# A change to a kernel

A Trainium2 kernel in raw Bass. Each change is traced through the code before it is run; then its result is given, and at the end why.

## The inputs

From the reference program:

~~~python
kernel_name = 'mk_xattn_ffn_d1_seqx_r8_c3f5f6'
~~~

The reference program's inputs, by name, type and shape:

~~~text
x: float32 [4, 512, 128]
ctx_1024: float32 [4, 77, 128]
mask_BxS2_bf0: bool [4, 77]
L0_xattn_Wq: float32 [128, 128]
L0_xattn_bq: float32 [128]
L0_xattn_Wk: float32 [128, 128]
L0_xattn_bk: float32 [128]
L0_xattn_Wv: float32 [128, 128]
L0_xattn_bv: float32 [128]
L0_xattn_Wo: float32 [128, 128]
L0_xattn_bo: float32 [128]
L0_ffn_w_r1: float32 [128, 32]
L0_ffn_b_r1: float32 [32]
L0_ffn_w_r2: float32 [32, 8]
L0_ffn_b_r2: float32 [8]
L0_ffn_w_h1: float32 [128, 32]
L0_ffn_b_h1: float32 [32]
L0_ffn_w_h2: float32 [32, 1]
L0_ffn_b_h2: float32 [1]
L0_ffn_expert_w1: float32 [8, 256, 64]
L0_ffn_expert_b1: float32 [8, 64]
L0_ffn_expert_w2: float32 [8, 64, 384]
L0_ffn_expert_b2: float32 [8, 384]
L0_ffn_w_s1: float32 [256, 64]
L0_ffn_b_s1: float32 [64]
L0_ffn_w_s2: float32 [64, 384]
L0_ffn_b_s2: float32 [384]
L0_ffn_shared_weight: float32 []
L0_ffn_w_f1: float32 [128, 256]
L0_ffn_b_f1: float32 [256]
L0_ffn_w_f2: float32 [256, 128]
L0_ffn_b_f2: float32 [128]
L0_ffn_integration_weight: float32 [128]
L0_ffn_mu: float32 [128]
~~~

## The kernel

This version passes the check below. Parts that the changes do not touch are left out, as marked.

~~~python
from contextlib import ExitStack
import numpy as np
import concourse.bass as bass
from concourse import mybir
F32 = mybir.dt.float32
F32R = mybir.dt.float32r
BF16 = mybir.dt.bfloat16
U32 = mybir.dt.uint32
U8 = mybir.dt.uint8
ACT = mybir.ActivationFunctionType
ALU = mybir.AluOpType
AX_X = mybir.AxisListType.X
P = 128
B, S, D = 4, 512, 128
KL = 77
NH, DH = 16, 8
NG = 4
NS = 4
ROWS = 32
ONE_ROW = 3 * DH
NT = S // P
E, H = 8, 64
NK = E * H // P
NB = B
ONE_UNIT = H
LAST = 2 * NB - 1
NEG = -float(2 ** 100)
EPS = 1e-5
DT = 0.1
EXP_LN, GELU_TANH = 6, 10
G_BANKS = 3
MASK_ROUNDED = (3, 5, 7, 8)
POOL_CLEARS = 9
KEYS_CLEARED = 5
# ... lines 35 to 49 left out
PLACES = {
# ... lines 51 to 53 left out
    "S": ((-16.04, None, -15.64, None), 0.75), "mT": ((-3.14, -2.18, None, None), 0),
    "sc": ((-1.83, None, None, None), 1), "exp": ((None, 0, None, None), 1), "pv": ((1.57, None, None, None), 1),
    "ev": ((None, 15.7, 16.99, None), 0), "norm": ((None, None, 17.18, None), 0),
    "o": ((19.11, None, 20.07, None), 0), "o2r": ((None, 20.0, None, None), 0), "o2x": ((None, None, 22.19, None), 0),
    "x2T": ((24.03, 25.17, None, None), 0), "r1": ((25.21, 26.09, None, None), 0),
    "lg": ((27.34, None, 27.87, None), 0), "lge": ((None, 29.66, None, None), 0),
    "lgx": ((None, None, 29.75, 33.39), 0), "bc": ((34.03, 34.63, 35.42, None), 1.21),
}
SETUP = {
    "selmax": ((None, None, -12.24, None), 0), "clear": ((None, None, -61.93, None), 0),
    "vecs": ((-4.61, -1.21, None, None), 0), "prep": ((None, None, -40.09, None), 0),
    "cols": ((-35.68, -33.14, None, None), 0), "ctxT": ((-41.13, -34.9, None, None), 0),
    "kput": ((None, -30.295, None, None), 0.01), "kproj": ((-34.86, -30.31, -30.84, None), 0.01),
    "vproj": ((-17.39, None, -16.97, None), 0), "setup2": ((None, 0.78, 1.31, None), 0),
    "w2split": ((None, None, None, -3.1), 0), "w1split": ((None, None, None, 8.32), 0),
}
FIRST_FFN = {
# ... lines 71 to 75 left out
STEP = 24
FFN_PLACES = {
# ... lines 78 to 88 left out
TAIL = (("h1", "f1a", "f1b"), ("h2", "f2"))
LAST_FFN = {
    ("known", 7, 0): (None, None, None, 192.22), ("sp", 7, 2): (None, 183.61, None, None),
    ("gt", 7, 2): (None, 195.38, None, None), ("mix", 7, 2): (None, None, 194.55, None),
    ("fin", 6, 0): (198.24, None, 194.99, None),
}
ENGINES = ("pe", "act", "dve", "pool")
STAGE_COUNT = {"q": NG, "S": NG * NT, "sc": NH, "exp": NH, "pv": NH, "bc": 4, "kproj": NG, "kput": NG}
def engine_order(engine):
    e = ENGINES.index(engine)
    placed = []
    for table, batches in ((PLACES, B), (SETUP, 1)):
        for stage, (at, pitch) in table.items():
            if at[e] is not None:
                placed += [(at[e] + NH * b + pitch * k, (stage, b, k)) for b in range(batches) for k in range(STAGE_COUNT.get(stage, 1))]
    placed += [(at[e], key) for key, at in FIRST_FFN.items() if at[e] is not None]
    placed.sort(key=lambda item: item[0])
    order = [key for at, key in placed]
    placed = [(STEP * s + at[e], (stage, s, k)) for (stage, k), at in FFN_PLACES.items() if at[e] is not None for s in range(2 * NB)]
    placed += [(at[e], ("known", LAST, 0)) for key, at in LAST_FFN.items() if key[0] == "known" and at[e] is not None]
    placed = [(LAST_FFN[key][e] if key in LAST_FFN else at, key) for at, key in placed]
    placed = [(at, key) for at, key in placed if key not in order and (key[0] != "fin" or key[1] >= NB)]
    placed.sort(key=lambda item: item[0])
    return order + [key for at, key in placed]
def act_steps(stage, i, k):
    if stage == "tail":
        return len(TAIL[k]) * len(parts(i))
    if stage in ("gt", "halves"):
        return 1 if i < NB else 3 if (stage, i, k) == ("gt", LAST, 2) else 2
    return {"ln1r": 2, "cols": 3, "vecs": 2, "ctxT": 1, "kput": 2, "kproj": 1, "setup2": 1, "xT": 1, "q": 1, "mT": 1, "exp": 1, "ev": 1, "o2r": 2,
            "x2T": 1, "r1": 1, "lge": 1, "bc": 1, "w1": NK + 1, "sp": 3}.get(stage, 0)
def dve_steps(stage, i, k):
    if stage == "mix":
        return (4, 3, 8)[k] if i < NB else (5, 4, 10 if i < LAST else 11)[k]
    if stage == "fin":
        return len(parts(i))
    if stage == "tail":
        return 2 * len(parts(i))
    if stage == "bc":
        return k % 2
    return {"ln1": 9, "ln1x": 8, "clear": 13, "prep": 10, "selmax": 1, "kproj": 3, "vproj": NG, "setup2": 10, "q": 1, "S": 1, "ev": 1, "norm": 2,
            "o": 10, "o2x": 8, "lg": 11, "lgx": 4, "round": 1, "mask": 2 * NK}.get(stage, 0)
def pool_steps(stage, i, k):
    if stage == "halves":
        return 1 if i < NB else 2
    return {"xbo": 1, "w1split": 2, "lgx": 4, "w2split": 2, "low": NK if k < 2 else 1, "add": 2, "known": 2}.get(stage, 0)
def max_read(s, k):
    return 1
def parts(s):
    return [slice(0, S)] if s < 2 * NB - 1 else [slice(0, S // 2), slice(S // 2, S)]
class Done:
    def __init__(self, order, steps, total=0):
        self.before, self.steps = {}, steps
        for stage in order:
            self.before[stage] = total
            total += steps(*stage)
    def __call__(self, stage, b, k=0, i=None):
        return self.before[(stage, b, k)] + (self.steps(stage, b, k) if i is None else i)
def bank_jobs(order):
    jobs, used, turn = {}, [0] * G_BANKS, 0
    for stage, b, k in order:
# ... lines 150 to 155 left out
        elif stage in ("cols", "vecs", "ctxT", "kproj", "vproj", "xT", "q", "mT", "S", "o", "x2T", "r1", "lg", "bc"):
# ... lines 157 to 165 left out
def xattn_moe_kernel(nc, x, ctx, mask, Wq, bq, Wk, bk, Wv, bv, Wo, bo, w_r1, b_r1, w_r2, b_r2, w_h1, b_h1,
# ... lines 167 to 170 left out
    act_at, dve_at = Done(order["act"], act_steps), Done(order["dve"], dve_steps)
    pool_at = Done(order["pool"], pool_steps, POOL_CLEARS + 1)
    with ExitStack() as stack:
        def sb(name, shape, dt=F32):
            return stack.enter_context(nc.sbuf_tensor(name, shape, dt))
        def sem(name):
            return stack.enter_context(nc.semaphore(name))
# ... lines 178 to 180 left out
        ones = sb("ones", [P, P])
# ... lines 182 to 186 left out
        rs = sb("rs", [P, 2, 5, NT])
        xn = sb("xn", [P, 2, NT, D])
        xnT = sb("xnT", [P, 2, S])
        taken = sb("taken", [P, 2, S], F32R)
        qs = sb("qs", [P, 2, NG, S], F32R)
        KB = sb("KB", [P, B, NG, NS, KL], F32R)
        VB = sb("VB", [P, B, NS, NG, ROWS])
        OB = sb("OB", [P, NG, ROWS])
        ctx_tok = sb("ctx_tok", [P, B, D])
        ctxT = sb("ctxT", [P, B * KL])
        bv_row = sb("bv_row", [KL, D])
        mask_words = sb("mask_words", [1, B * KL // 4], U32)
        mask_row = sb("mask_row", [1, B * KL])
        sel_mask = sb("sel_mask", [1, NS, ROWS])
        qk_rows = sb("qk_rows", [2 * NG, NS, DH])
        qk_arr = sb("qk_arr", [2 * NG, NS, ROWS])
        qk_cols = sb("qk_cols", [P, 2, NG])
        qk_taken = sb("qk_taken", [P, 2, NG])
        W_att = sb("W_att", [P, 4, D])
        Wq_sb, Wk_sb, Wv_sb, Wo_sb = (W_att[:, i, :] for i in range(4))
        WqA = sb("WqA", [P, NG, NS, ROWS])
        WkA = sb("WkA", [P, NG, NS, ROWS])
        sel_max = sb("sel_max", [P, NH, KL], F32R)
        m_tok = sb("m_tok", [P, 2, NT, P])
        mT = sb("mT", [P, 2, S], F32R)
        PT = sb("PT", [P, 3, S])
        rden = sb("rden", [P, S])
        oT = sb("oT", [P, 2, S])
        w_r1_sb = sb("w_r1_sb", [P, D // 4])
        w_r2_sb = sb("w_r2_sb", [D // 4, E])
        br2_row = sb("br2_row", [P, E])
        hr = sb("hr", [D // 4, S])
# ... lines 219 to 225 left out
        vec_rows = sb("vec_rows", [V_END, P])
        cols = sb("cols", [P, V_END])
# ... lines 228 to 235 left out
        b2_s = sb("b2_s", [P, 3 * D], BF16)
        wf1_sb = sb("wf1_sb", [P, 2 * D])
        wf2_sb = sb("wf2_sb", [P, 2, D])
        wh1_sb = sb("wh1_sb", [P, P])
        wh2_col = sb("wh2_col", [P, 1])
        wh2_sb = sb("wh2_sb", [P, P])
        xT = sb("xT", [P, NB, S])
        Wb = sb("Wb", [P, 2, NB, S])
        Ib = sb("Ib", [P, 2, NB, S], BF16)
        OH = sb("OH", [P, 2, NB, S], BF16)
        hid = sb("hid", [P, NK + 1, S])
        w2_in = hid[:].rearrange("p j s -> p (j s)")[:, 0:(NK + 1) * 3 * D].rearrange("p (j o) -> p j o", o=3 * D)
# ... lines 248 to 250 left out
        b2_rep = staged[0:3 * E, 3 * S:3 * S + 3 * D]
        shared_hi = sb("shared_hi", [P, S], F32R)
        keys_split = Wb[:].rearrange("p u b s -> p (u b s)")[:, 0:2 * B * KL].rearrange("p (i b k) -> p i b k", i=2, b=B)
        mask_hi = qs[:].rearrange("p u g s -> p (u g) s")
        mask_lo = KB[:].rearrange("p b g j k -> p (b g j k)")[:, 0:2 * NK * S].rearrange("p (u s) -> p u s", s=S)
        shared_lo = taken[:, 0, :]
        vT = VB[:].rearrange("p b j g r -> p b (j g r)")
        flat = [t[:].rearrange("p u t d -> p u (t d)") for t in (xn, m_tok)]
        st_b, st_g = [flat[0][:, 0, :], xnT[:, 1, :]], [flat[1][:, u, :] for u in range(2)]
        st_a = [t[:].rearrange("p g j r -> p (g j r)") for t in (WqA, WkA)]
        acc_g, acc_a = oT[:, 0, :], xnT[:, 0, :]
        nerr, tmp = ctx_tok[:].rearrange("p b d -> p (b d)"), W_att[:].rearrange("p w d -> p (w d)")
        x_hi, x_lo = (sel_max[:].rearrange("p h k -> p (h k)")[:, i * S:(i + 1) * S] for i in range(2))
        v_hi, v_lo = taken[:, 1, :], mT[:, 0, :]
        xnext, hh = oT[:, 1, :], flat[0][:, 1, :]
        fh = diag_w[:].rearrange("p u t d -> p u (t d)")
        th, rf, zf = rden, PT[:, 0, :], PT[:, 1, :]
        bank = [stack.enter_context(nc.psum_tensor(f"bank{i}", [P, 512], F32)) for i in range(8)]
        G = bank[0:3]
        ST = bank[3:6]
        NUM, DEN = bank[6], bank[7]
        CT = [[bank[3], bank[4], bank[5]], [bank[6], bank[7], bank[2]]]
        const_in, vec_in, attw_in, ctx_in, proj_in, ffnw_in = (
            sem(n) for n in ("const_in", "vec_in", "attw_in", "ctx_in", "proj_in", "ffnw_in"))
        x_in = [sem(f"x_in{b}") for b in range(B)]
        out_done = sem("out_done")
        act_done, dve_done, pool_done = sem("act_done"), sem("dve_done"), sem("pool_done")
        bank_full = [sem(f"bank_full{i}") for i in range(G_BANKS)]
        scores_full, pv_done, stream_full = sem("scores_full"), sem("pv_done"), sem("stream_full")
        block = stack.enter_context(nc.Block())
        N_VEC, N_ATT, N_CTX, N_PROJ, N_FFN = 9, 5, 1, 5, 19
        def chunks(s):
            return 2 if s < NB else 3
        def chunk_order(s, k):
            return [0, 2, 1] if (s, k) == (LAST, 2) else [0, 1, 2][:chunks(s)] if k < 2 else [1, 2, 0] if s >= NB else [1, 0]
        def chunk_no(s, k, q):
            if k == 2 and q < chunks(s):
                q = chunk_order(s, k).index(q)
            return sum(3 * chunks(i) for i in range(s)) + k * chunks(s) + q
# ... lines 290 to 303 left out
        before = {}
# ... lines 305 to 309 left out
        def await_product(eng, key):
            i, n = jobs[key]
            eng.wait_ge(bank_full[i], n + 1)
            return G[i]
        @block.sync
        def _(sp):
            def load(dst, src, signal):
                with nc.allow_non_contiguous_dma(reason="small parameters"):
                    sp.dma_start(dst, src).then_inc(signal, 16)
            def row(v):
                return v.rearrange("(a n) -> a n", a=1)
# ... lines 321 to 324 left out
            load(Wq_sb, Wq, attw_in)
            load(qk_rows[0:NG], bq.rearrange("(j g d) -> g j d", j=NS, g=NG), attw_in)
            load(qk_rows[NG:2 * NG], bk.rearrange("(j g d) -> g j d", j=NS, g=NG), attw_in)
            load(mask_words[:], row(mask), attw_in)
            load(Wv_sb, Wv, proj_in)
            load(bv_row[:], bv.partition_broadcast(KL), proj_in)
            load(Wo_sb, Wo, proj_in)
            load(bo_row[:], bo.partition_broadcast(P), proj_in)
            load(br2_row[:], b_r2.partition_broadcast(P), proj_in)
            load(x_tok[:, 1], x[1].rearrange("(t p) d -> p t d", p=P), x_in[1])
            sp.wait_ge(pool_done, 4)
            load(vec_rows[V_B1:V_B1 + 4, :], e_b1.rearrange("(k e) h -> k (e h)", e=2), vec_in)
            load(vec_rows[V_BS1:V_BS1 + 1, 0:H], row(b_s1), vec_in)
# ... lines 338 to 362 left out
            for b in range(B):
                cut = parts(NB + b)
                for h, part in enumerate(cut):
                    sp.wait_ge(dve_done, dve_at("fin", NB + b, 0, h + 1))
                    tiles = slice(part.start // P, part.stop // P)
                    sp.dma_start(out[b].rearrange("(t p) d -> p t d", p=P)[:, tiles], x_tok[:, b, tiles]).then_inc(out_done, 16)
            sp.wait_ge(out_done, 16 * sum(len(parts(NB + b)) for b in range(B)))
        @block.gpsimd
        def _(pool):
            n = [0]
            def step(ins):
                ins.then_inc(pool_done, 1)
                n[0] += 1
                if n[0] > 1:
                    pool.wait_ge(pool_done, n[0] - 1)
            def clears():
                tiles = [vec_rows[:], w2_in[:, NK], wh1_sb[:], wh2_col[:], KB[:].bitcast(F32), VB[:], m_tok[:], PT[:], b2_s[:]]
                assert len(tiles) == POOL_CLEARS
                for t in tiles:
                    step(pool.memset(t, 0.0))
                pool.wait_ge(const_in, 16)
                step(pool.tensor_copy(ident_bf[:], ident))
            clears()
            for stage, b, k in order["pool"]:
                if stage == "w1split":
                    pool.wait_ge(ffnw_in, 16 * N_FFN)
                    step(pool.tensor_copy(w1_hi[:], w1_in))
                    pool.wait_ge(pool_done, n[0])
                    step(pool.tensor_tensor(w1_lo[:], w1_in, w1_hi[:].bitcast(F32), ALU.subtract))
                elif stage == "halves":
# ... lines 393 to 396 left out
                elif stage == "w2split":
                    pool.wait_ge(ffnw_in, 16 * N_FFN)
                    step(pool.tensor_copy(w2_hi[:], w2_in))
                    pool.wait_ge(pool_done, n[0])
                    step(pool.tensor_tensor(w2_lo[:], w2_in, w2_hi[:].bitcast(F32), ALU.subtract))
                elif stage == "low" and k < 2:
                    if b == 0:
                        pool.wait_ge(scores_full, B * NH)
                    else:
                        pool.wait_ge(stream_full, chunk_no(b - 1, k + 1, chunks(b - 1)))
# ... lines 407 to 414 left out
                elif stage == "known":
                    pool.wait_ge(pool_done, n[0])
                    step(pool.tensor_tensor(acc_g, acc_g, nerr, ALU.mult))
                    step(pool.tensor_tensor(acc_a, acc_a, vT[:, b % NB, :], ALU.mult))
                elif stage == "add":
                    u = (3 * b + k) % 2
                    pool.wait_ge(dve_done, dve_at("mix", b, k))
                    step(pool.tensor_tensor(acc_a, acc_a, st_b[u] if b < NB else st_a[u], ALU.add))
                    step(pool.tensor_tensor(acc_g, acc_g, st_g[u] if b < NB else st_b[u], ALU.add))
                elif stage == "xbo":
                    pool.wait_ge(proj_in, 16 * N_PROJ)
                    pool.wait_ge(dve_done, dve_at("ln1x", b))
                    step(pool.tensor_tensor(x_tok[:, b], x_tok[:, b], bo_row[:].unsqueeze(1).to_broadcast([P, NT, D]), ALU.add))
                elif stage == "lgx":
                    pool.wait_ge(dve_done, dve_at("lgx", b))
                    if b > 0:
                        pool.wait_ge(act_done, act_at("bc", b - 1, 3))
                    eye = ident.unsqueeze(1).to_broadcast([P, NT, P])
                    for slot in range(2):
# ... lines 434 to 438 left out
        def _(pe):
            def open_bank(key):
                if key in before:
                    pe.wait_ge(*read_by(before[key]))
                return G[jobs[key][0]]
            def full(key, last):
                last.then_inc(bank_full[jobs[key][0]], 1)
            def ffn_stage(stage, s, k):
                c, second = s % NB, s >= NB
                if stage == "w1":
                    if s == 0:
                        pe.wait_ge(pool_done, pool_at("w1split", 0))
                    pe.wait_ge(pool_done, pool_at("halves", s))
                    for j in range(NK + 1):
                        t = open_bank((stage, s, j))
# ... lines 454 to 459 left out
                elif stage == "w2":
                    n = 3 * s + k
                    if n == 0:
                        pe.wait_ge(act_done, act_at("exp", B - 1, NH - 1))
                    if n == 1:
                        pe.wait_ge(act_done, act_at("ev", B - 1))
                        pe.wait_ge(dve_done, dve_at("ev", B - 1))
                    if n == 3 * NB + 1:
                        pe.wait_ge(*read_by(last_g2))
# ... lines 469 to 472 left out
                    if k == 0:
                        pe.wait_ge(pool_done, pool_at("low", s, 2))
                    else:
                        pe.wait_ge(dve_done, dve_at("mask", s, k - 1))
# ... lines 477 to 515 left out
            for stage, b, k in order["pe"]:
                if (stage, b, k) in jobs and stage in PLACES | SETUP:
                    t = open_bank((stage, b, k))
                if stage == "cols":
                    pe.wait_ge(dve_done, dve_at("prep", 0))
                    pe.wait_ge(const_in, 16)
                    full((stage, b, k), pe.transpose(t[:, 0:2 * NG], qk_arr[:].rearrange("p j r -> p (j r)"), ident[0:2 * NG, 0:2 * NG]))
                elif stage == "vecs":
                    pe.wait_ge(vec_in, 16 * N_VEC)
                    full((stage, b, k), pe.transpose(t[:, 0:V_END], vec_rows[:], ident[0:V_END, 0:V_END]))
                elif stage == "ctxT":
                    pe.wait_ge(const_in, 16)
                    pe.wait_ge(ctx_in, 16 * N_CTX)
                    for i in range(B):
                        last = pe.transpose(t[:, i * KL:(i + 1) * KL], ctx_tok[0:KL, i, :], ident[0:KL, 0:KL])
                    full((stage, b, k), last)
                elif stage == "kproj":
                    pe.wait_ge(act_done, act_at("ctxT", 0))
                    pe.wait_ge(dve_done, dve_at("prep", 0))
                    pe.matmul(t[:, 0:B * KL], lhsT=WkA[:, k], rhs=ctxT[:], start=True, stop=False)
                    full((stage, b, k), pe.matmul(t[:, 0:B * KL], lhsT=sel_mask[0:1], rhs=mask_row[0:1], start=False, stop=True))
                elif stage == "vproj":
                    pe.wait_ge(proj_in, 16 * N_PROJ)
                    for i in range(B):
                        last = pe.matmul(t[0:KL, i * D:(i + 1) * D], lhsT=ctxT[:, i * KL:(i + 1) * KL], rhs=Wv_sb, start=True, stop=True)
                    full((stage, b, k), last)
                elif stage == "xT":
                    pe.wait_ge(dve_done, dve_at("ln1x", b))
                    for i in range(NT):
                        last = pe.transpose(t[:, i * P:(i + 1) * P], xn[:, 0, i, :], ident)
                    full((stage, b, k), last)
                elif stage == "q":
                    pe.wait_ge(act_done, act_at("xT", b))
                    full((stage, b, k), pe.matmul(t[:], lhsT=WqA[:, k], rhs=xnT[:, b % 2, :], start=True, stop=True))
                elif stage == "S":
                    g, i = k // NT, k % NT
                    if b == 0 and k == 0:
                        pe.wait_ge(dve_done, dve_at("kproj", 0, NG - 1))
                        pe.wait_ge(act_done, act_at("kput", 0, NG - 1))
                    if i == 0:
                        pe.wait_ge(dve_done, dve_at("q", b, g))
# ... lines 557 to 563 left out
                elif stage == "sc":
                    g, j, n = k // NS, k % NS, b * NH + k
                    if k == 0:
                        pe.wait_ge(act_done, act_at("mT", b))
                        pe.wait_ge(dve_done, dve_at("selmax", 0))
                    if n >= 3:
                        pe.wait_ge(act_done, act_at("exp", (n - 3) // NH, (n - 3) % NH))
                    pe.matmul(ST[n % 3][0:KL, :], lhsT=KB[:, b, g, j, :], rhs=qs[:, b % 2, g, :], start=True, stop=False)
                    pe.matmul(ST[n % 3][0:KL, :], lhsT=sel_max[:, NG * j + g, :], rhs=mT[:, b % 2, :],
                              start=False, stop=True).then_inc(scores_full, 1)
                elif stage == "pv":
                    g, j, n = k // NS, k % NS, b * NH + k
                    if b == 0 and k == 0:
                        pe.wait_ge(dve_done, dve_at("vproj", 0))
                    if b > 0 and k == 0:
                        pe.wait_ge(act_done, act_at("ev", b - 1))
                        pe.wait_ge(dve_done, dve_at("ev", b - 1))
                    pe.wait_ge(act_done, act_at("exp", b, k))
                    pe.matmul(NUM[ROWS * j:ROWS * (j + 1), :], lhsT=VB[:, b, j, g, :], rhs=PT[:, n % 3, :],
                              start=(g == 0), stop=(g == NG - 1))
                    pe.matmul(DEN[ROWS * j:ROWS * (j + 1), :], lhsT=OB[:, g, :], rhs=PT[:, n % 3, :],
                              start=(g == 0), stop=(g == NG - 1)).then_inc(pv_done, 1)
                elif stage == "o":
                    pe.wait_ge(dve_done, dve_at("norm", b))
                    for i in range(NT):
                        last = pe.matmul(t[:, i * P:(i + 1) * P], lhsT=oT[:, b % 2, i * P:(i + 1) * P], rhs=Wo_sb, start=True, stop=True)
                    full((stage, b, k), last)
# ... lines 591 to 595 left out
                elif stage == "r1":
                    if b == 0:
                        pe.wait_ge(ffnw_in, 16 * N_FFN)
                    pe.wait_ge(act_done, act_at("x2T", b))
                    full((stage, b, k), pe.matmul(t[0:D // 4, :], lhsT=w_r1_sb[:], rhs=xT[:, b, :], start=True, stop=True))
# ... lines 601 to 605 left out
                elif stage == "bc":
                    pe.wait_ge(pool_done, pool_at("lgx", b, 0, k + 1))
                    if k % 2 == 0:
                        last = pe.matmul(t[:], lhsT=ones[:], rhs=diag_w[:, k // 2], start=True, stop=True)
# ... lines 610 to 615 left out
        def _(act):
            n = [0]
            def step(ins):
                ins.then_inc(act_done, 1)
                n[0] += 1
                if n[0] > 1:
                    act.wait_ge(act_done, n[0] - 1)
            def settle():
                act.wait_ge(act_done, n[0])
            def rstd(r):
                step(act.activation(rs[:, r, 0, :], rs[:, r, 3, :], ACT.Ln))
                settle()
                step(act.activation(rs[:, r, 1, :], rs[:, r, 0, :], ACT.Exp, scale=-0.5))
            loaded = [None]
            def functions(chosen):
                if loaded[0] != chosen:
                    act.add_instruction(mybir.InstLoadActFuncSet(name=nc.get_next_instruction_name(), act_func_set_id=chosen, ins=[], outs=[]))
                    loaded[0] = chosen
# ... lines 634 to 636 left out
            for stage, b, k in order["act"]:
                if stage in needs:
                    functions(needs[stage])
                if stage == "ln1r":
                    act.wait_ge(dve_done, dve_at("ln1", b))
                    rstd(0)
                elif stage == "cols":
# ... lines 644 to 658 left out
                elif stage in ("kproj", "q"):
                    t = await_product(act, (stage, b, k))
                    act.wait_ge(act_done, act_at("cols", 0))
                    use = splits.index((stage, b, k))
                    if use >= 2:
# ... lines 664 to 668 left out
                elif stage == "kput":
                    act.wait_ge(dve_done, dve_at("kproj", 0, k, 1))
                    act.wait_ge(pool_done, KEYS_CLEARED)
                    for j in (0, 1):
                        r = slice(ROWS * j, ROWS * (j + 1))
# ... lines 674 to 677 left out
                        await_product(act, ("q", b - 2, NG - 1))
                    step(act.activation(xnT[:, b % 2, :], t[:], ACT.Copy))
                elif stage == "ev":
                    act.wait_ge(pv_done, NH * (b + 1))
                    if b >= 2:
                        await_product(act, ("o", b - 2, 0))
                    step(act.activation(oT[:, b % 2, :], NUM[:], ACT.Copy))
                elif stage == "mT":
                    t = await_product(act, (stage, b, k))
                    if b >= 2:
                        act.wait_ge(scores_full, NH * (b - 1))
                    step(act.activation(mT[:, b % 2, :], t[:], ACT.Copy, scale=-1.0))
                elif stage == "exp":
                    i = b * NH + k
                    act.wait_ge(scores_full, i + 1)
                    if i == 0:
                        act.wait_ge(pool_done, POOL_CLEARS)
                    if i >= 3:
                        act.wait_ge(pv_done, i - 2)
                    step(act.activation(PT[0:KL, i % 3, :], ST[i % 3][0:KL, :], ACT.Exp, scale=float(DH) ** -0.5))
                elif stage == "o2r":
                    act.wait_ge(dve_done, dve_at("o", b))
                    rstd(1)
                elif stage == "x2T":
                    t = await_product(act, (stage, b, k))
                    step(act.activation(xT[:, b, :], t[:], ACT.Copy))
# ... lines 704 to 714 left out
                elif stage == "halves":
                    s, c = b, b % NB
                    if s == 0:
                        act.wait_ge(scores_full, B * NH)
                        act.wait_ge(dve_done, dve_at("q", B - 1, NG - 1))
                    else:
# ... lines 721 to 726 left out
                elif stage == "w1":
                    s = b
                    if s > 0:
                        act.wait_ge(dve_done, dve_at("mask", s - 1, 1))
                        act.wait_ge(pool_done, pool_at("low", s - 1, 2))
                    else:
                        act.wait_ge(pool_done, pool_at("w2split", 0))
                    for j in range(NK + 1):
                        t = await_product(act, (stage, s, j))
# ... lines 736 to 774 left out
                elif stage == "sp":
# ... lines 776 to 779 left out
                    if k == 0 and b > 0:
                        act.wait_ge(pool_done, pool_at("add", b - 1, 1))
                    if i == -2:
                        act.wait_ge(bank_full[jobs[("xT", B - 1, 0)][0]], jobs[("xT", B - 1, 0)][1] + 1)
                    act.wait_ge(stream_full, chunk_no(b, k, 0) + 1)
                    step(act.activation(st_b[u], CT[u][0][:], ACT.Abs))
# ... lines 786 to 792 left out
        def _(dve):
            n = [0]
            def step(ins):
                ins.then_inc(dve_done, 1)
                n[0] += 1
                if n[0] > 1:
                    dve.wait_ge(dve_done, n[0] - 1)
            def settle():
                dve.wait_ge(dve_done, n[0])
            def row_stats(r, src):
                for t in range(NT):
                    step(dve.bn_stats(stats[:, r, t, :], src[:, t, :]))
                settle()
                for t in range(NT):
                    step(dve.bn_aggr(mv[:, r, t, :], stats[:, r, t, :]))
                settle()
                step(dve.tensor_scalar(rs[:, r, 3, :], mv[:, r, :, 1], EPS, None, ALU.add))
            def norm_rows(r, src):
                v, y, s1, y2 = rs[:, r, 3, :], rs[:, r, 1, :], rs[:, r, 2, :], rs[:, r, 4, :]
                step(dve.tensor_tensor(s1, y, y, ALU.mult))
                settle()
                step(dve.tensor_tensor(s1, s1, v, ALU.mult))
                settle()
                step(dve.tensor_scalar(s1, s1, -0.5, 1.5, ALU.mult, ALU.add))
                settle()
                step(dve.tensor_tensor(y2, y, s1, ALU.mult))
                settle()
                for t in range(NT):
                    step(dve.tensor_scalar(xn[:, r, t, :], src[:, t, :], mv[:, r, t, 0:1], rs[:, r, 4, t:t + 1],
                                           ALU.subtract, ALU.mult))
            for stage, b, k in order["dve"]:
# ... lines 824 to 826 left out
                elif stage == "ln1x":
                    dve.wait_ge(act_done, act_at("ln1r", b))
                    if b > 0:
                        await_product(dve, ("xT", b - 1, 0))
                    norm_rows(0, x_tok[:, b])
                elif stage == "clear":
                    for t in (WqA[:], WkA[:], qk_arr[:], sel_mask[:], OB[:]):
                        step(dve.memset(t, 0.0))
                    step(dve.memset(ones[:], 1.0))
                    step(dve.memset(ones_bf[:], 1.0))
                    step(dve.memset(qk_arr[0:NG, :, ONE_ROW:ONE_ROW + 1], 1.0))
                    step(dve.memset(sel_mask[0:1, :, ONE_ROW:ONE_ROW + 1], 1.0))
                    for g in range(NG):
                        step(dve.memset(OB[:, g, DH * g:DH * (g + 1)], 1.0))
                elif stage == "prep":
                    dve.wait_ge(attw_in, 16 * N_ATT)
                    settle()
                    for arr, w in ((WkA, Wk_sb), (WqA, Wq_sb)):
                        wv = w[:].rearrange("p (j g d) -> p g j d", j=NS, g=NG)
                        for part in range(3):
# ... lines 847 to 853 left out
                elif stage in ("kproj", "q"):
# ... lines 855 to 857 left out
                    if stage == "q":
                        if b >= 2:
                            dve.wait_ge(scores_full, NH * (b - 2) + NS * (k + 1))
                        step(dve.scalar_tensor_tensor(qs[:, b % 2, k, :], t[:], qk_cols[:, 0, k:k + 1], high, ALU.add, ALU.subtract))
                    else:
                        if k >= 2:
                            dve.wait_ge(act_done, act_at("kput", 0, k - 2))
                        step(dve.scalar_tensor_tensor(
                            keys_split[:, k % 2], t[:, 0:B * KL].rearrange("p (b k) -> p b k", b=B), qk_cols[:, 1, k:k + 1],
                            high[:, 0:B * KL].rearrange("p (b k) -> p b k", b=B), ALU.add, ALU.subtract))
                        settle()
                        dve.wait_ge(pool_done, KEYS_CLEARED)
                        for j in (2, 3):
                            r = slice(ROWS * j, ROWS * (j + 1))
                            step(dve.tensor_copy(KB[r, :, k, j, :], keys_split[r, k % 2]))
                elif stage == "vproj":
                    t = await_product(dve, (stage, b, k))
                    dve.wait_ge(pool_done, POOL_CLEARS)
                    for g in range(NG):
                        step(dve.tensor_tensor(
                            VB[0:KL, :, :, g, DH * g:DH * (g + 1)],
                            t[0:KL, :].rearrange("p (b j g d) -> p b j g d", b=B, j=NS, g=NG)[:, :, :, g, :],
                            bv_row[:].rearrange("p (j g d) -> p j g d", j=NS, g=NG)[:, :, g, :].unsqueeze(1).to_broadcast([KL, B, NS, DH]),
                            ALU.add))
                elif stage == "setup2":
                    dve.wait_ge(ffnw_in, 16 * N_FFN)
                    dve.wait_ge(act_done, act_at("setup2", 0))
                    step(dve.tensor_copy(hid[H:P, NK, :], ident[H:P, ONE_UNIT:ONE_UNIT + 1].to_broadcast([P - H, S])))
                    step(dve.tensor_scalar(half[:, 0:1], bh2[:], 0.5, None, ALU.mult))
                    step(dve.tensor_scalar(half[:, 1:2], cols[:, V_IW:V_IW + 1], 0.5, None, ALU.mult))
# ... lines 888 to 898 left out
                elif stage == "S":
                    g, i = k // NT, k % NT
                    if b >= 2 and k == 0:
                        await_product(dve, ("mT", b - 2, 0))
                    elif k == 0:
                        dve.wait_ge(pool_done, POOL_CLEARS)
                    t = await_product(dve, (stage, b, k))
                    heads = m_tok[:, b % 2, i, 0:NH].rearrange("p (j g) -> p g j", g=NG)[:, g, :]
                    step(dve.tensor_reduce(heads, t[:, 0:NS * KL].rearrange("p (j k) -> p j k", j=NS), AX_X, ALU.max))
                elif stage == "ev":
                    dve.wait_ge(pv_done, NH * (b + 1))
                    step(dve.tensor_copy(rden[:], DEN[:]))
                elif stage == "norm":
                    settle()
                    step(dve.reciprocal(rden[:], rden[:]))
                    settle()
                    dve.wait_ge(act_done, act_at("ev", b))
                    step(dve.tensor_tensor(oT[:, b % 2, :], oT[:, b % 2, :], rden[:], ALU.mult))
                elif stage == "o":
                    t = await_product(dve, (stage, b, k))
                    dve.wait_ge(pool_done, pool_at("xbo", b))
                    step(dve.tensor_tensor(x_tok[:, b].rearrange("p t d -> p (t d)"), t[:], x_tok[:, b].rearrange("p t d -> p (t d)"), ALU.add))
                    settle()
                    row_stats(1, x_tok[:, b])
                elif stage == "o2x":
                    dve.wait_ge(act_done, act_at("o2r", b))
                    if b > 0:
                        await_product(dve, ("x2T", b - 1, 0))
                    norm_rows(1, x_tok[:, b])
                elif stage == "lg":
# ... lines 929 to 932 left out
                    if b > 0:
                        dve.wait_ge(pool_done, pool_at("lgx", b - 1))
                    for i in range(NT):
                        step(dve.max(mx[:, i, :], logits[:, i, :]))
# ... lines 937 to 950 left out
                elif stage == "bc" and k % 2:
                    dve.wait_ge(act_done, act_at("bc", b, k))
                    step(dve.tensor_scalar(OH[:, k // 2, b, :], Ib[:, k // 2, b, :], cst[:, C_ONEHOT:C_ONEHOT + 1], None, ALU.is_equal))
                elif stage == "round":
                    if b > 0:
                        dve.wait_ge(stream_full, chunk_no(b - 1, 1, 0))
                        dve.wait_ge(pool_done, pool_at("low", b - 1, 2))
                    dve.wait_ge(act_done, act_at("w1", b))
                    step(dve.tensor_copy(shared_hi[:], hid[:, NK, :]))
                elif stage == "mask":
# ... lines 961 to 963 left out
                    else:
                        dve.wait_ge(scores_full, B * NH)
                    if (s, k) > (0, 0):
                        dve.wait_ge(pool_done, pool_at("low", s if k else s - 1, 1 - k))
                    def rounded(j):
                        step(dve.tensor_copy(mask_hi[:, k * NK + j, :], masked[:, j, :]))
# ... lines 970 to 1070 left out
INPUTS = ["x", "ctx_1024", "mask_BxS2_bf0", "L0_xattn_Wq", "L0_xattn_bq", "L0_xattn_Wk", "L0_xattn_bk", "L0_xattn_Wv",
# ... lines 1072 to 1076 left out
def kernel(**inputs):
# ... lines 1078 to 1081 left out
    for name in INPUTS + ["shape_constants"]:
# ... lines 1083 to 1088 left out
        args.append(nc.dram_tensor(f"in_{name}_dram", a.shape, mybir.dt.from_np(a.dtype), kind="ExternalInput").ap())
    args.append(nc.dram_tensor("out_0_dram", (B, S, D), F32, kind="ExternalOutput").ap())
# ... lines 1091 to 1094 left out
~~~

## The check

Each version is built for the chip and then run in the instruction-level simulator with its race detector on. The run must end, and the outputs must be finite and agree with the reference within bounds. A version can fail by a data race, a semaphore race, a deadlock, NaN or inf, wrong values, a read of memory that it has not written, or a refusal by the build. The simulator fills memory that was never written with NaN and refuses most reads of bytes that still belong to an earlier tile.

## Change 1, to the kernel above

~~~diff
--- before.py
+++ after.py
@@ -57,9 +57,10 @@
     "o": ((19.11, None, 20.07, None), 0), "o2r": ((None, 20.0, None, None), 0), "o2x": ((None, None, 22.19, None), 0),
     "x2T": ((24.03, 25.17, None, None), 0), "r1": ((25.21, 26.09, None, None), 0),
     "lg": ((27.34, None, 27.87, None), 0), "lge": ((None, 29.66, None, None), 0),
-    "lgx": ((None, None, 29.75, 33.39), 0), "bc": ((34.03, 34.63, 35.42, None), 1.21),
+    "vput": ((None, None, None, -8), 0), "lgx": ((None, None, 29.75, 33.39), 0), "bc": ((34.03, 34.63, 35.42, None), 1.21),
 }
 SETUP = {
+    "ones": ((None, None, None, -50), 0),
     "selmax": ((None, None, -12.24, None), 0), "clear": ((None, None, -61.93, None), 0),
     "vecs": ((-4.61, -1.21, None, None), 0), "prep": ((None, None, -40.09, None), 0),
     "cols": ((-35.68, -33.14, None, None), 0), "ctxT": ((-41.13, -34.9, None, None), 0),
@@ -93,6 +94,7 @@
     ("fin", 6, 0): (198.24, None, 194.99, None),
 }
 ENGINES = ("pe", "act", "dve", "pool")
+PAIRED = {"sc": (0, -0.9), "pv": (0.4, -0.5)}
 STAGE_COUNT = {"q": NG, "S": NG * NT, "sc": NH, "exp": NH, "pv": NH, "bc": 4, "kproj": NG, "kput": NG}
 def engine_order(engine):
     e = ENGINES.index(engine)
@@ -100,7 +102,8 @@
     for table, batches in ((PLACES, B), (SETUP, 1)):
         for stage, (at, pitch) in table.items():
             if at[e] is not None:
-                placed += [(at[e] + NH * b + pitch * k, (stage, b, k)) for b in range(batches) for k in range(STAGE_COUNT.get(stage, 1))]
+                placed += [(at[e] + NH * b + pitch * k + PAIRED.get(stage, (0, 0))[k % 2], (stage, b, k))
+                           for b in range(batches) for k in range(STAGE_COUNT.get(stage, 1))]
     placed += [(at[e], key) for key, at in FIRST_FFN.items() if at[e] is not None]
     placed.sort(key=lambda item: item[0])
     order = [key for at, key in placed]
@@ -115,7 +118,7 @@
         return len(TAIL[k]) * len(parts(i))
     if stage in ("gt", "halves"):
         return 1 if i < NB else 3 if (stage, i, k) == ("gt", LAST, 2) else 2
-    return {"ln1r": 2, "cols": 3, "vecs": 2, "ctxT": 1, "kput": 2, "kproj": 1, "setup2": 1, "xT": 1, "q": 1, "mT": 1, "exp": 1, "ev": 1, "o2r": 2,
+    return {"ln1r": 2, "cols": 3, "vecs": 2, "ctxT": 1, "kput": 2, "kproj": 1, "setup2": 1, "xT": 1, "q": 1, "mT": 1, "exp": 1, "ev": NS, "o2r": 2,
             "x2T": 1, "r1": 1, "lge": 1, "bc": 1, "w1": NK + 1, "sp": 3}.get(stage, 0)
 def dve_steps(stage, i, k):
     if stage == "mix":
@@ -126,14 +129,21 @@
         return 2 * len(parts(i))
     if stage == "bc":
         return k % 2
-    return {"ln1": 9, "ln1x": 8, "clear": 13, "prep": 10, "selmax": 1, "kproj": 3, "vproj": NG, "setup2": 10, "q": 1, "S": 1, "ev": 1, "norm": 2,
+    return {"ln1": 9, "ln1x": 8, "clear": 8, "prep": 10, "selmax": 1, "kproj": 3, "vproj": 1, "setup2": 10, "q": 1, "S": 1, "ev": NS, "norm": 2,
             "o": 10, "o2x": 8, "lg": 11, "lgx": 4, "round": 1, "mask": 2 * NK}.get(stage, 0)
 def pool_steps(stage, i, k):
     if stage == "halves":
         return 1 if i < NB else 2
-    return {"xbo": 1, "w1split": 2, "lgx": 4, "w2split": 2, "low": NK if k < 2 else 1, "add": 2, "known": 2}.get(stage, 0)
+    return {"xbo": 1, "w1split": 2, "lgx": 4, "w2split": 2, "low": NK if k < 2 else 1, "add": 2, "known": 2, "ones": 2 * NG, "vput": 2 * NG}.get(stage, 0)
 def max_read(s, k):
     return 1
+def place_of(j):
+    return 2 * (j % 2) + j // 2
+def num_rows(j):
+    return slice(ROWS * place_of(j), ROWS * (place_of(j) + 1))
+def den_rows(j):
+    other = place_of(j) ^ 1
+    return slice(ROWS * other, ROWS * (other + 1))
 def parts(s):
     return [slice(0, S)] if s < 2 * NB - 1 else [slice(0, S // 2), slice(S // 2, S)]
 class Done:
@@ -190,8 +200,8 @@
         taken = sb("taken", [P, 2, S], F32R)
         qs = sb("qs", [P, 2, NG, S], F32R)
         KB = sb("KB", [P, B, NG, NS, KL], F32R)
-        VB = sb("VB", [P, B, NS, NG, ROWS])
-        OB = sb("OB", [P, NG, ROWS])
+        VO = sb("VO", [P, 2, NS, NG, 2, ROWS])
+        values = sb("values", [KL, B, D])
         ctx_tok = sb("ctx_tok", [P, B, D])
         ctxT = sb("ctxT", [P, B * KL])
         bv_row = sb("bv_row", [KL, D])
@@ -209,7 +219,7 @@
         sel_max = sb("sel_max", [P, NH, KL], F32R)
         m_tok = sb("m_tok", [P, 2, NT, P])
         mT = sb("mT", [P, 2, S], F32R)
-        PT = sb("PT", [P, 3, S])
+        PT = sb("PT", [P, 4, S])
         rden = sb("rden", [P, S])
         oT = sb("oT", [P, 2, S])
         w_r1_sb = sb("w_r1_sb", [P, D // 4])
@@ -254,7 +264,7 @@
         mask_hi = qs[:].rearrange("p u g s -> p (u g) s")
         mask_lo = KB[:].rearrange("p b g j k -> p (b g j k)")[:, 0:2 * NK * S].rearrange("p (u s) -> p u s", s=S)
         shared_lo = taken[:, 0, :]
-        vT = VB[:].rearrange("p b j g r -> p b (j g r)")
+        vT = VO[:].rearrange("p u j g h r -> p (u j g h r)").rearrange("p (b n) -> p b n", b=B)
         flat = [t[:].rearrange("p u t d -> p u (t d)") for t in (xn, m_tok)]
         st_b, st_g = [flat[0][:, 0, :], xnT[:, 1, :]], [flat[1][:, u, :] for u in range(2)]
         st_a = [t[:].rearrange("p g j r -> p (g j r)") for t in (WqA, WkA)]
@@ -268,7 +278,7 @@
         bank = [stack.enter_context(nc.psum_tensor(f"bank{i}", [P, 512], F32)) for i in range(8)]
         G = bank[0:3]
         ST = bank[3:6]
-        NUM, DEN = bank[6], bank[7]
+        PV = bank[6:8]
         CT = [[bank[3], bank[4], bank[5]], [bank[6], bank[7], bank[2]]]
         const_in, vec_in, attw_in, ctx_in, proj_in, ffnw_in = (
             sem(n) for n in ("const_in", "vec_in", "attw_in", "ctx_in", "proj_in", "ffnw_in"))
@@ -278,7 +288,7 @@
         bank_full = [sem(f"bank_full{i}") for i in range(G_BANKS)]
         scores_full, pv_done, stream_full = sem("scores_full"), sem("pv_done"), sem("stream_full")
         block = stack.enter_context(nc.Block())
-        N_VEC, N_ATT, N_CTX, N_PROJ, N_FFN = 9, 5, 1, 5, 19
+        N_VEC, N_ATT, N_CTX, N_PROJ, N_FFN = 9, 5, 1, 8, 19
         def chunks(s):
             return 2 if s < NB else 3
         def chunk_order(s, k):
@@ -328,7 +338,8 @@
             load(mask_words[:], row(mask), attw_in)
             load(Wv_sb, Wv, proj_in)
             load(bv_row[:], bv.partition_broadcast(KL), proj_in)
-            load(Wo_sb, Wo, proj_in)
+            for j in range(NS):
+                load(W_att[ROWS * place_of(j):ROWS * (place_of(j) + 1), 3, :], Wo[ROWS * j:ROWS * (j + 1)], proj_in)
             load(bo_row[:], bo.partition_broadcast(P), proj_in)
             load(br2_row[:], b_r2.partition_broadcast(P), proj_in)
             load(x_tok[:, 1], x[1].rearrange("(t p) d -> p t d", p=P), x_in[1])
@@ -376,7 +387,7 @@
                 if n[0] > 1:
                     pool.wait_ge(pool_done, n[0] - 1)
             def clears():
-                tiles = [vec_rows[:], w2_in[:, NK], wh1_sb[:], wh2_col[:], KB[:].bitcast(F32), VB[:], m_tok[:], PT[:], b2_s[:]]
+                tiles = [vec_rows[:], w2_in[:, NK], wh1_sb[:], wh2_col[:], KB[:].bitcast(F32), VO[:], m_tok[:], PT[:], b2_s[:]]
                 assert len(tiles) == POOL_CLEARS
                 for t in tiles:
                     step(pool.memset(t, 0.0))
@@ -421,6 +432,20 @@
                     pool.wait_ge(dve_done, dve_at("mix", b, k))
                     step(pool.tensor_tensor(acc_a, acc_a, st_b[u] if b < NB else st_a[u], ALU.add))
                     step(pool.tensor_tensor(acc_g, acc_g, st_g[u] if b < NB else st_b[u], ALU.add))
+                elif stage == "ones":
+                    pool.wait_ge(pool_done, POOL_CLEARS)
+                    for g in range(NG):
+                        for half_of in range(2):
+                            step(pool.memset(VO[:, :, 2 * half_of:2 * half_of + 2, g, 1 - half_of, DH * g:DH * (g + 1)], 1.0))
+                elif stage == "vput":
+                    pool.wait_ge(dve_done, dve_at("vproj", 0))
+                    if b >= 2:
+                        pool.wait_ge(pv_done, NH * (b - 1))
+                    for g in range(NG):
+                        for half_of in range(2):
+                            heads = slice(2 * half_of, 2 * half_of + 2)
+                            step(pool.tensor_copy(VO[0:KL, b % 2, heads, g, half_of, DH * g:DH * (g + 1)],
+                                                  values[:, b].rearrange("p (j g d) -> p j g d", j=NS, g=NG)[:, heads, g, :]))
                 elif stage == "xbo":
                     pool.wait_ge(proj_in, 16 * N_PROJ)
                     pool.wait_ge(dve_done, dve_at("ln1x", b))
@@ -573,15 +598,13 @@
                               start=False, stop=True).then_inc(scores_full, 1)
                 elif stage == "pv":
                     g, j, n = k // NS, k % NS, b * NH + k
-                    if b == 0 and k == 0:
-                        pe.wait_ge(dve_done, dve_at("vproj", 0))
+                    if k == 0:
+                        pe.wait_ge(pool_done, pool_at("vput", b))
                     if b > 0 and k == 0:
                         pe.wait_ge(act_done, act_at("ev", b - 1))
                         pe.wait_ge(dve_done, dve_at("ev", b - 1))
                     pe.wait_ge(act_done, act_at("exp", b, k))
-                    pe.matmul(NUM[ROWS * j:ROWS * (j + 1), :], lhsT=VB[:, b, j, g, :], rhs=PT[:, n % 3, :],
-                              start=(g == 0), stop=(g == NG - 1))
-                    pe.matmul(DEN[ROWS * j:ROWS * (j + 1), :], lhsT=OB[:, g, :], rhs=PT[:, n % 3, :],
+                    pe.matmul(PV[j // 2][2 * ROWS * (j % 2):2 * ROWS * (j % 2 + 1), :], lhsT=VO[:, b % 2, j, g].rearrange("p h r -> p (h r)"), rhs=PT[:, n % 4, :],
                               start=(g == 0), stop=(g == NG - 1)).then_inc(pv_done, 1)
                 elif stage == "o":
                     pe.wait_ge(dve_done, dve_at("norm", b))
@@ -681,7 +704,8 @@
                     act.wait_ge(pv_done, NH * (b + 1))
                     if b >= 2:
                         await_product(act, ("o", b - 2, 0))
-                    step(act.activation(oT[:, b % 2, :], NUM[:], ACT.Copy))
+                    for j in range(NS):
+                        step(act.activation(oT[num_rows(j), b % 2, :], PV[j // 2][num_rows(j), :], ACT.Copy))
                 elif stage == "mT":
                     t = await_product(act, (stage, b, k))
                     if b >= 2:
@@ -692,9 +716,9 @@
                     act.wait_ge(scores_full, i + 1)
                     if i == 0:
                         act.wait_ge(pool_done, POOL_CLEARS)
-                    if i >= 3:
-                        act.wait_ge(pv_done, i - 2)
-                    step(act.activation(PT[0:KL, i % 3, :], ST[i % 3][0:KL, :], ACT.Exp, scale=float(DH) ** -0.5))
+                    if i >= 4:
+                        act.wait_ge(pv_done, i - 3)
+                    step(act.activation(PT[0:KL, i % 4, :], ST[i % 3][0:KL, :], ACT.Exp, scale=float(DH) ** -0.5))
                 elif stage == "o2r":
                     act.wait_ge(dve_done, dve_at("o", b))
                     rstd(1)
@@ -830,14 +854,12 @@
                         await_product(dve, ("xT", b - 1, 0))
                     norm_rows(0, x_tok[:, b])
                 elif stage == "clear":
-                    for t in (WqA[:], WkA[:], qk_arr[:], sel_mask[:], OB[:]):
+                    for t in (WqA[:], WkA[:], qk_arr[:], sel_mask[:]):
                         step(dve.memset(t, 0.0))
                     step(dve.memset(ones[:], 1.0))
                     step(dve.memset(ones_bf[:], 1.0))
                     step(dve.memset(qk_arr[0:NG, :, ONE_ROW:ONE_ROW + 1], 1.0))
                     step(dve.memset(sel_mask[0:1, :, ONE_ROW:ONE_ROW + 1], 1.0))
-                    for g in range(NG):
-                        step(dve.memset(OB[:, g, DH * g:DH * (g + 1)], 1.0))
                 elif stage == "prep":
                     dve.wait_ge(attw_in, 16 * N_ATT)
                     settle()
@@ -872,13 +894,7 @@
                             step(dve.tensor_copy(KB[r, :, k, j, :], keys_split[r, k % 2]))
                 elif stage == "vproj":
                     t = await_product(dve, (stage, b, k))
-                    dve.wait_ge(pool_done, POOL_CLEARS)
-                    for g in range(NG):
-                        step(dve.tensor_tensor(
-                            VB[0:KL, :, :, g, DH * g:DH * (g + 1)],
-                            t[0:KL, :].rearrange("p (b j g d) -> p b j g d", b=B, j=NS, g=NG)[:, :, :, g, :],
-                            bv_row[:].rearrange("p (j g d) -> p j g d", j=NS, g=NG)[:, :, g, :].unsqueeze(1).to_broadcast([KL, B, NS, DH]),
-                            ALU.add))
+                    step(dve.tensor_tensor(values[:], t[0:KL, :].rearrange("p (b d) -> p b d", b=B), bv_row[:].unsqueeze(1).to_broadcast([KL, B, D]), ALU.add))
                 elif stage == "setup2":
                     dve.wait_ge(ffnw_in, 16 * N_FFN)
                     dve.wait_ge(act_done, act_at("setup2", 0))
@@ -907,7 +923,8 @@
                     step(dve.tensor_reduce(heads, t[:, 0:NS * KL].rearrange("p (j k) -> p j k", j=NS), AX_X, ALU.max))
                 elif stage == "ev":
                     dve.wait_ge(pv_done, NH * (b + 1))
-                    step(dve.tensor_copy(rden[:], DEN[:]))
+                    for j in reversed(range(NS)):
+                        step(dve.tensor_copy(rden[num_rows(j), :], PV[j // 2][den_rows(j), :]))
                 elif stage == "norm":
                     settle()
                     step(dve.reciprocal(rden[:], rden[:]))
~~~

### Trace

1. The hunks in order.
- `PLACES` and `SETUP` gain the pool stages `vput` (at -8, four batches) and `ones` (at -50, once).
- `PAIRED` shifts the PE positions of `sc` and `pv` by the parity of k.
- Step counts change: ACT `ev` 1 to 4, DVE `clear` 13 to 8, `vproj` 4 to 1, `ev` 1 to 4, pool `ones` and `vput` 8 each.
- `place_of`, `num_rows` and `den_rows` are new.
- `VB` and `OB` become `VO` and `values`. `PT` gets a fourth slot. `vT` becomes a view of `VO`. Banks 6 and 7 become `PV`.
- `N_PROJ` goes from 5 to 8, and `Wo` loads in four pieces.
- The pool clears `VO`, then writes ones and values into it.
- The two `pv` matmuls become one with 64 output rows. ACT and DVE `ev` copy four row blocks each, and `exp` uses `i % 4`.
- The DVE `clear` loses the `OB` memsets. `vproj` loses its pool wait and writes `values`.

2. Are the counts right? `clear` issues 4 zero memsets, 2 whole-tile ones, and the `qk_arr` and `sel_mask` rows: 8. `vproj` issues 1, each `ev` issues `NS` = 4, and `ones` and `vput` issue 4 times 2 = 8. The pool clear list still has 9 tiles in the same order, `KB` fifth, so `KEYS_CLEARED` holds and `pool_at` still starts at 10. The `proj_in` loads are Wv, bv, four of Wo, bo and br2: 8. All match.

3. PE order for batch 0. `sc` k=0..5 falls at -1.83, -1.73, 0.17, 0.27, 2.17, 2.27. `pv` k=0..3 falls at 1.97, 2.07, 3.97, 4.07. The order is sc0 sc1 sc2 sc3 pv0 pv1 sc4 sc5 pv2 pv3. Both streams stay ascending in k, so `scores_full` and `pv_done` still count heads in order.

4. Can this order deadlock with `exp`? sc3 waits for exp0, sc4 for exp1 and sc5 for exp2. exp2 needs sc2 only. exp4 needs sc4 and `pv_done >= 1`, which is pv0, ahead of sc4. In the middle, sc9 (at 6.27) waits for exp6, which needs sc6 and pv2 (3.97). At the seam, pv12 and pv13 (13.97, 14.07) precede sc16 (14.17), which waits for exp13, which needs pv9. pv14 and pv15 sit at 15.97 and 16.07 and need exp14 and exp15, both before ACT `ev` at 15.7. pv16 at 17.97 waits for both `ev` stages, whose only new need is pv15. In the last batch exp63 needs pv59, at 60.07. No cycle appears in the printed stages.

5. PT reuse. exp i writes slot `i % 4`, last read by pv i-4, and `pv_done >= i - 3` counts that matmul. Is slot 3 zero in rows 77 to 127? The clear covers all of `PT[:]`, and exp0 waits for `POOL_CLEARS` before any exp issues. The PE reaches PT only behind an exp wait. Score bank reuse, `ST[i % 3]`, keeps its own wait.

6. Contents of VO. For j=0,1 values go to h=0 and ones to h=1; for j=2,3 the reverse, from `1 - half_of`. Both touch columns 8g to 8g+8, and the rest stays zero. The `ones` stage covers both u slots and all partitions, and PT rows from 77 up are zero, so those rows add nothing. `ones` waits for all nine clears. `vput` writes the other h, so it never erases the ones.

7. Who orders `vput`? It waits for `dve_at("vproj", 0)`, the completed write of `values`. For b=2 it waits for `pv_done >= 16`, all of batch 0, before rewriting u=0; for b=3 it waits for 32. pv0 of each batch waits for `pool_at("vput", b)`, which also covers the clear and the ones. Pool position 24 (b=2) lies behind pv15 at 16.07 and ahead of pv0 of batch 2 at 33.97. The operands are [77,2,8] in SBUF on both sides, so GpSimd never meets PSUM.

8. Does `vproj` still need its removed pool wait? It guarded the cleared `VB`; `values` is never cleared. `S` at k=0 keeps its own `POOL_CLEARS` wait for `m_tok`. `values[:]` is written for all 77 rows and 512 columns from `t[0:KL, :]`. `bv_row` is covered by the PE wait on `proj_in` followed by `bank_full`.

9. The PV matmul. lhsT is [128, 64] and the output is rows 0-63 or 64-127 of bank 6 or 7. Row map: j=0 gives bank 6, numerator 0-31, denominator 32-63; j=1 bank 6, 64-95 and 96-127; j=2 bank 7, denominator 0-31, numerator 32-63; j=3 bank 7, denominator 64-95, numerator 96-127. `place_of` gives 0, 2, 1, 3, and `den_rows` flips the low bit: all agree.

10. Do four open groups destroy each other? The Trainium skill's PSUM page says a starting matmul clears bits over its bank and the quadrants it writes. Bank 6 has j=0 in quadrants 0,1 and j=1 in 2,3; bank 7 likewise for j=2,3. The starts at g=0 reach only their own quadrants, so later g values accumulate.

11. Do the ACT and DVE `ev` reads collide? ACT reads bank 6 quadrants 0 and 2, bank 7 quadrants 1 and 3. DVE reads bank 7 quadrants 2 and 0, bank 6 quadrants 3 and 1. No bank and quadrant pair is shared, whatever the timing; the skill's PSUM page finds different quadrants of one bank clean. The reversed DVE loop makes even a shared bank rarer. A checker that goes by whole bank would remain a risk, since nothing orders the two engines.

12. Operand legality of `rden[num_rows(j)]` from `den_rows(j)`: 32 rows starting on a multiple of 32, one PSUM input, an SBUF output in another quadrant. The Trainium skill's VectorE page ties its hang to two SBUF inputs, absent here. The four blocks fill all 128 rows of `rden` and, on ACT, of `oT`. `norm` settles its own copies and waits for ACT's complete `ev` count.

13. Output projection. oT row 32*place_of(j)+8g+d holds head dimension 32j+8g+d, and the load puts `Wo[ROWS * j:...]` at the same place. The contraction is permuted alike on both sides.

14. `vT` is 2*4*4*2*32 = 2048 floats, as in `VB`, but its batches 0 and 1 now lie on VO slot 0, live until batch 2. Its writer is in left-out lines. The printed reader, `known`, is an FFN stage, and w2 with n=1 waits for the last `ev`, so an early write is not shown. SBUF grows by 2048 + 2048 - 512 = 3584 bytes; several tiles are left out, so the total cannot be formed.

15. No printed line yields a fault. The riskiest new access is the unordered pair of `ev` reads in banks 6 and 7, closed by `other = place_of(j) ^ 1`, which keeps the quadrants apart. The unseen `vT` writer and the SBUF total remain smaller doubts. The forecast is a pass.

Verdict before the run: it passes the check (chance of passing: 82 in 100).

### Result

The version passed the check. It also gave the right result on a Trainium2 chip.

## Why change 1 passed

A near version deadlocked:

~~~text
DeadlockException: Deadlock detected!
simulate(): machine quiescent with 35 timeline(s) still parked — deadlock:
  core 0 I-101: parked on SemWait { wait: SyncWait { sync_type: semaphore, id: 112, ant_name: Some("dve_done"), wait_mode: sem_ge_imm, wait_value: Some(574), wait_reg: None }, receive_overhead_ns: 0 }
  core 0 I-214: parked on SemWait { wait: SyncWait { sync_type: semaphore, id: 118, ant_name: Some("pv_done"), wait_mode: sem_ge_imm, wait_value: Some(16), wait_reg: None }, receive_overhead_ns: 35 }
[cut]
~~~

From that version to this one:

~~~diff
--- before.py
+++ after.py
@@ -95,5 +95,5 @@
 }
 ENGINES = ("pe", "act", "dve", "pool")
-PAIRED = {"sc": (0, -0.9), "pv": (0.9, 0)}
+PAIRED = {"sc": (0, -0.9), "pv": (0.4, -0.5)}
 STAGE_COUNT = {"q": NG, "S": NG * NT, "sc": NH, "exp": NH, "pv": NH, "bc": 4, "kproj": NG, "kput": NG}
 def engine_order(engine):
~~~

It holds because every PE instruction that ACT's `ev` needs is queued ahead of the PE instruction that needs something behind `ev`. The tightest place is the end of a batch, with the same offsets after batches 0, 1 and 2; batch 0 comes first. ACT's order is exp15 at 15, `ev` at 15.7, exp16 at 16, and `ev` opens with `act.wait_ge(pv_done, NH * (b + 1))`, a wait for 16. On the PE, sc19 (at 16.27) waits for exp16 through `act_at("exp", (n - 3) // NH, (n - 3) % NH)`. So pv15 must precede sc19.

With `"pv": (0.4, -0.5)`, pv14 falls at 15.97 and pv15 at 16.07, before sc18 at 16.17 and sc19 at 16.27. With the near version's `(0.9, 0)`, they fall at 16.47 and 16.57, behind both. Then sc19 waits for exp16, exp16 is queued behind `ev`, and `ev` waits for pv15, queued behind sc19. The message's I-214, parked on `pv_done` with value 16, fits that ACT `ev`, its DVE counterpart or the pool's `vput` of batch 2, which also waits for 16; all three lack pv15; I-101 on `dve_done` 574 is likely downstream.

The deciding rule, in-order queues closing a cycle of waits, comes from the order tables and waits in the code, and the message agrees. Elsewhere, `other = place_of(j) ^ 1` keeps the two `ev` readers in different quadrants, which the PSUM page finds clean.

The trace in hindsight. The forecast was right. Step 4 decided it: it placed pv14 and pv15 at 15.97 and 16.07 with only exp14 and exp15, ahead of ACT `ev`, as needs. It did not name the narrowest pair, pv15 before sc19 at 16.27, though its check of sc16 at 14.17 came close. Step 14 rested on left-out lines for the `vT` writer and the SBUF total, and step 11 left open a checker that goes by whole bank. The pass settles the SBUF fit and the checker's acceptance of the `ev` reads; no fault from the `vT` writer showed in the simulator or on the chip.

To carry over. When per-parity offsets reorder one engine's queue, check the batch seam: the last `pv` that another engine's `ev` waits for must be queued before the first `sc` that waits for an `exp` behind that `ev`.
